# A change to a kernel

A Trainium2 kernel in raw Bass. Each change is traced through the code before it is run; then its result is given, and at the end why.

## The inputs

From the reference program:

~~~python
kernel_name = 'mk_early_fusion_d1_tok_img768_r4_7822e2'
~~~

The reference program's inputs, by name, type and shape:

~~~text
x: float32 [32, 3, 224, 224]
txt: float32 [32, 128, 192]
L0_tok_W_lin: float32 [192, 768]
L0_tok_b_lin: float32 [192]
L0_tok_cls_token: float32 [1, 192]
L0_attn_qkv_w: float32 [3, 192, 192]
L0_attn_c_proj_w: float32 [192, 192]
L0_ffn_shared_gate: float32 [192, 384]
L0_ffn_shared_up: float32 [192, 384]
L0_ffn_shared_down: float32 [384, 192]
L0_ffn_routed_gate: float32 [3, 192, 384]
L0_ffn_routed_up: float32 [3, 192, 384]
L0_ffn_routed_down: float32 [3, 384, 192]
L0_ffn_router_w: float32 [192, 3]
L0_ffn_routing_bias: float32 [3]
~~~

## The kernel

This version passes the check below. Parts that the changes do not touch are left out, as marked.

~~~python
from contextlib import ExitStack
import concourse.bass as bass
from concourse import mybir
F32 = mybir.dt.float32
F32R = mybir.dt.float32r
I32 = mybir.dt.int32
ALU = mybir.AluOpType
ACT = mybir.ActivationFunctionType
AX_X = mybir.AxisListType.X
BATCH, CHANNELS, IMAGE = 32, 3, 224
GRID = 14
PATCH = IMAGE // GRID
PATCH_DIM = CHANNELS * PATCH * PATCH
PATCHES = GRID * GRID
TXT, DIM = 128, 192
HEADS, HEAD_DIM = 12, 16
EXPERTS, INNER = 3, 384
FFNS = EXPERTS + 1
TOKENS = 1 + PATCHES + TXT
LN_EPS, RMS_EPS, ATTN_SCALE = 1e-5, 1.1920928955078125e-07, 0.12
RSQRT_MAGIC = 0x5F3759DF
RSQRT_STEPS = 11
P = 128
H = 64
KT = PATCH_DIM // P
TILES = 3
SEEN = 1 + PATCHES
# ... lines 28 to 31 left out
COLS = 2 * P + COLS2
COLS1 = COLS - P
TILE_AT = [0, P, 2 * P]
TILE_COLS = [P, P, COLS2]
QK = 2 * DIM
REST = DIM - P
WIDE = DIM + REST
BLOCKS = DIM // H
PAIRS = HEADS // 2
GROUP = 4
GROUPS = HEADS // GROUP
SLOT = 32
HALF_V = DIM // 2
QV = DIM + HALF_V
P_LAST = COLS
P_MID = COLS + COLS2
P_COLS = P_MID + COLS1
W_QKV, W_PROJ = 0, 3 * DIM
W_ROWS = 4 * DIM
R_COLS = EXPERTS + EXPERTS % 2
CHUNKS = INNER // P
UNITS = FFNS * CHUNKS
SUMS = 2 * FFNS
SPLIT_AT = [0, 4, 8, 10, 11, 12]
QKV_BANK = [6, 0, 2]
N2_BANK = [3, 0, 1]
VALUE_BANK = [2, 3, 0]
KEEP_BANK = [6, 7, 2, 5]
XT_BANK, YT_BANK, EMBED_BANK, ROUTER_BANK, ROUTE_BANK, PROJ_BANK = 6, 4, 2, 0, 1, 0
SPLIT_PARTS = len(SPLIT_AT) - 1
class Signal:
    def __init__(self, sem, per_batch):
        self.sem, self.per_batch = sem, per_batch
    def at(self, batch, count):
        return self.per_batch * batch + count
def later(batch):
    return not (isinstance(batch, int) and batch == 0)
def build(nc, xp, txt, w_tok, bias, cls, w_a, w_b, w_ffn, w_route, w_down, b_router, rot_cos, rot_sin,
          mask, identity, out):
    with ExitStack() as ctx:
        def sb(name, shape, dt=F32):
            return ctx.enter_context(nc.sbuf_tensor(name, shape, dt))
        def signal(name, per_batch):
            return Signal(ctx.enter_context(nc.semaphore(name)), per_batch)
        def f32(view):
            return view.bitcast(F32)
        ident = sb("ident", [P, P])
        ident_r = sb("ident_r", [P, P], F32R)
        bias_rows = sb("bias_rows", [P, 2, DIM])
        router_bias = sb("router_bias", [R_COLS, 1])
        cos_t = sb("cos_t", [P, TILES, 2 * HEAD_DIM])
        sin_t = sb("sin_t", [P, TILES, HEAD_DIM])
# ... lines 84 to 89 left out
        wf = sb("wf", [P, UNITS, BLOCKS, 2, P], F32R)
        wr = sb("wr", [P, BLOCKS, R_COLS], F32R)
        w_down_s = sb("w_down_s", [P, UNITS, DIM])
        x_s = sb("x_s", [P, KT, SEEN])
# ... lines 94 to 96 left out
        rstd = sb("rstd", [P, 4, TILES])
        rows = sb("rows", [P, TILES, BLOCKS, 2, H])
        xt = sb("xt", [P, 4, COLS], F32R)
        rms = sb("rms", [P, 4, TILES * 2 * HEADS])
        rotated = sb("rotated", [P, TILES * 2 * HEADS, HEAD_DIM])
# ... lines 102 to 105 left out
        residual = sb("residual", [P, TILES, DIM])
        qt = sb("qt", [P, PAIRS, COLS], F32R)
        kt = sb("kt", [P, PAIRS, COLS], F32R)
        probs = sb("probs", [P, HEADS, P_COLS])
        y_cols = sb("y_cols", [P, GROUPS, COLS])
        y_wide = sb("y_wide", [P, TILES, WIDE])
        row_sum = sb("row_sum", [P, TILES, HEADS])
        h1 = sb("h1", [P, TILES, DIM])
        stats2 = sb("stats2", [P, TILES, 6])
        mean_var2 = sb("mean_var2", [P, TILES, 2])
        rstd2 = sb("rstd2", [P, 4, TILES])
        xt2 = sb("xt2", [P, BLOCKS, 2, COLS], F32R)
        route_e = sb("route_e", [P, COLS])
        route = sb("route", [P, 8, TILES, EXPERTS])
        tanh_g = sb("tanh_g", [P, 2, COLS])
        gated = sb("gated", [P, 2, COLS])
        ht = sb("ht", [P, UNITS, COLS])
        o = sb("o", [P, TILES, DIM])
        squares = sb("squares", [P, TILES * QK])
        wide = rows[:].rearrange("p t b a d -> p t (b a d)")[:, :, 0:WIDE]
        ps = ctx.enter_context(nc.psum_tensor("ps", [P, 8, 512], F32))
        GATE, UP = (2, 4, 6), (3, 5, 7)
        s_const = ctx.enter_context(nc.semaphore("constants_loaded"))
        s_tok = ctx.enter_context(nc.semaphore("embed_weights_loaded"))
        s_rows = ctx.enter_context(nc.semaphore("raw_rows_loaded"))
        s_ffn = [ctx.enter_context(nc.semaphore(f"raw_ffn_{j}_loaded")) for j in range(SPLIT_PARTS)]
        s_down = ctx.enter_context(nc.semaphore("raw_down_loaded"))
        s_rows_split = ctx.enter_context(nc.semaphore("rows_split"))
        s_ffn_split = ctx.enter_context(nc.semaphore("ffn_split"))
        s_clear = ctx.enter_context(nc.semaphore("buffers_cleared"))
        s_power = ctx.enter_context(nc.semaphore("power_kept"))
        s_halve = ctx.enter_context(nc.semaphore("down_halved"))
# ... lines 138 to 167 left out
        xt2_hi = signal("xt2_hi", BLOCKS)
        route_exp = signal("route_exp", 1)
# ... lines 170 to 180 left out
        kt_kept = signal("kt_kept", GROUPS)
# ... lines 182 to 188 left out
        xt2_lo = signal("xt2_lo", BLOCKS)
        route_seen = signal("route_seen", 1)
# ... lines 191 to 197 left out
        pick_chain = signal("pick_chain", 7)
        def shaped(view, dims, offset=0):
            return bass.AP(view.tensor, view.offset + offset, [list(view.ap[0]), *dims])
        def accumulator(e, t):
            return ps[0:TILE_COLS[t], (6 if e == 1 else 4) + t // 2, (t % 2) * DIM:(t % 2 + 1) * DIM]
        def split_part(split, high):
            s = 0 if high == (split is q_split) else 1
            return shaped(split[:], [[4 * HEAD_DIM, TILES * PAIRS], [4, HEAD_DIM], [1, 2]], 2 * s)
        def rotated_part(a):
            return shaped(rotated[:], [[2 * HEAD_DIM, TILES * PAIRS], [2, HEAD_DIM], [1, 2]],
                          a * TILES * DIM)
        def qkv_part(t, at, width):
            return ps[:, QKV_BANK[t]:QKV_BANK[t] + 2, at:at + width]
# ... lines 211 to 217 left out
        def turns(engine, turn, last=BATCH - 2):
            with engine.Fori(2, last) as i:
                turn(i, True, True, True, True)
            for i in range(last, BATCH + 1):
                turn(i, i + 2 < BATCH, i + 1 < BATCH, i < BATCH, True)
        def first_turns(turn):
            turn(-1, True, True, False, False)
            turn(0, True, True, True, False)
            turn(1, True, True, True, True)
        @block.sync
        def _(sp):
# ... lines 229 to 247 left out
            def double_rows(m, kept):
                done = qk_doubled[m].sem
                sp.dma_start(f32(qt[1 - kept:P:2, m, :]), f32(qt[kept:P:2, m, :])).then_inc(done, 16)
                sp.dma_start(f32(kt[1 - kept:P:4, m, :]), f32(kt[kept + 2:P:4, m, :])).then_inc(done, 16)
                sp.dma_start(f32(kt[3 - kept:P:4, m, :]), f32(kt[kept:P:4, m, :])).then_inc(done, 16)
            def turn(i, E, L, A, F):
                b0, b1, b2, b3 = i + 2, i + 1, i, i - 1
                if L:
                    if A:
                        sp.wait_ge(h1_ready.sem, h1_ready.at(b2, 1))
                    sp.wait_ge(h0_ready.sem, h0_ready.at(b1, 2))
                    sp.wait_ge(txt_loaded.sem, txt_loaded.at(b1, 32))
# ... lines 260 to 268 left out
                if L:
                    for g in range(GROUPS):
                        sp.wait_ge(qt_kept.sem, qt_kept.at(b1, g + 1))
                        sp.wait_ge(kt_kept.sem, kt_kept.at(b1, g + 1))
                        double_rows(2 * g, 0)
                        double_rows(2 * g + 1, 1)
                if F:
                    sp.wait_ge(summed.sem, summed.at(b3, SUMS))
                    sp.dma_start(out[b3, 0:2 * P, :].rearrange("(t p) d -> p t d", p=P), o[:, 0:2, :]).then_inc(stored.sem, 16)
                    sp.dma_start(out[b3, 2 * P:TOKENS, :], o[0:REAL2, 2, :]).then_inc(stored.sem, 16)
            sp.wait_ge(embedded.sem, embedded.at(0, 1))
            sp.dma_start(x_s[:], xp[1]).then_inc(x_loaded.sem, 16)
# ... lines 281 to 284 left out
        def _(pe):
            def mm(dst, lhs, rhs, first, last):
                return nc.tensor.matmul(dst, lhs, rhs, start=first, stop=last)
            def turned(dst, src, n):
                return nc.tensor.transpose(dst, src, ident[0:n, 0:n])
            def tile_cols(t):
                return slice(TILE_AT[t], TILE_AT[t] + TILE_COLS[t])
            def split_by_rows(dst, act_t, cols, w0, w1):
                w = slice(w0, w1)
                dst = dst[0:cols.stop - cols.start]
                mm(dst, act_t[:, 0, cols], wa_hi[:, w], True, False)
                mm(dst, act_t[:, 0, cols], wa_lo[:, w], False, False)
                mm(dst, act_t[:, 1, cols], wa_hi[:, w], False, False)
                mm(dst, act_t[:, 2, cols], wb[:, w], False, False)
                return mm(dst, act_t[:, 3, cols], wb[:, w], False, True)
            def turn_wide(half, wide, bank, done):
                for t in range(TILES):
                    n = TILE_COLS[t]
                    last = turned(ps[:, bank + half, tile_cols(t)], wide[0:n, t, half * P:half * P + P], n)
                last.then_inc(done.sem, 1)
            def embed(b):
                pe.wait_ge(x_loaded.sem, x_loaded.at(b, 16))
                for t, n in enumerate((P, SEEN1)):
                    for j in range(KT):
                        last = mm(ps[0:n, EMBED_BANK, t * DIM:(t + 1) * DIM], x_s[:, j, t * P:t * P + n],
                                  w_tok_s[:, j, :], j == 0, j == KT - 1)
                last.then_inc(embedded.sem, 1)
            def unit(k, b, L, A):
                if k == 0:
                    pe.wait_ge(xt2_hi.sem, xt2_hi.at(b, BLOCKS))
                    pe.wait_ge(xt2_lo.sem, xt2_lo.at(b, BLOCKS))
                    if L:
                        pe.wait_ge(h0_ready.sem, h0_ready.at(b + 2, 2))
                    if A:
                        pe.wait_ge(qt_kept.sem, qt_kept.at(b + 1, 2))
                elif k == 1:
                    if later(b):
                        pe.wait_ge(summed.sem, summed.at(b - 1, SUMS))
                elif k == 2:
                    if A:
                        pe.wait_ge(qt_kept.sem, qt_kept.at(b + 1, GROUPS))
                        pe.wait_ge(kt_kept.sem, kt_kept.at(b + 1, GROUPS))
                else:
                    pe.wait_ge(h_ready.sem, h_ready.at(b, k - 2))
                for j in range(BLOCKS):
                    for w, x in ((0, 0), (0, 1), (1, 0)):
                        first, last = j + w + x == 0, j == BLOCKS - 1 and w == 1
                        mm(ps[:, GATE[k % 3], 0:COLS], wf[0:H, k, j, w, :], xt2[0:H, j, x, :], first, last)
                        done = mm(ps[:, UP[k % 3], 0:COLS], wf[H:P, k, j, w, :], xt2[H:P, j, x, :], first, last)
                done.then_inc(unit_done.sem, 1)
            def score(n, b, F):
                p = n // 2
                if n:
                    pe.wait_ge(exp_done.sem, exp_done.at(b, n))
                elif F:
                    pe.wait_ge(route_seen.sem, route_seen.at(b - 1, 1))
                if n % 2 == 0:
                    pe.wait_ge(qk_doubled[p].sem, qk_doubled[p].at(b, 48))
                for j in range(2):
                    r = slice(H * j, H * j + H)
                    if n % 2 == 0:
                        mm(ps[:, j, 0:COLS], kt[r, p, 0:P], qt[r, p, :], True, True)
                    else:
                        last = mm(ps[:, j, 0:COLS1], kt[r, p, P:2 * P], qt[r, p, P:COLS], True, True)
                if n % 2 == 0:
                    for j in range(2):
                        r = slice(H * j, H * j + H)
                        last = mm(ps[0:COLS2, j, P_LAST:P_MID], kt[r, p, tile_cols(2)], qt[r, p, tile_cols(2)], True, True)
                last.then_inc(score_done.sem, 1)
            def value(g, b, F):
                if g == 0:
                    pe.wait_ge(v_kept.sem, v_kept.at(b, TILES))
                    if F:
                        pe.wait_ge(h_ready.sem, h_ready.at(b - 1, UNITS - 2))
                elif g == 2:
                    pe.wait_ge(exp_done.sem, exp_done.at(b, 2 * PAIRS))
                pe.wait_ge(masked.sem, masked.at(b, 4 * g + 4))
# ... lines 362 to 369 left out
            def norm1_turn(b, F):
                pe.wait_ge(n1_applied.sem, n1_applied.at(b, 1))
                if F:
                    pe.wait_ge(h_ready.sem, h_ready.at(b - 2, UNITS))
                for half in range(2):
                    turn_wide(half, wide, XT_BANK, n1_turned)
            def y_to_rows(b):
                pe.wait_ge(y_kept.sem, y_kept.at(b, GROUPS))
                for t in range(TILES):
                    n = TILE_COLS[t]
                    for g in range(GROUPS):
                        last = turned(ps[0:n, t, g * P:(g + 1) * P], y_cols[:, g, tile_cols(t)], P)
                last.then_inc(y_turned.sem, 1)
            def project_qkv(t, b, A):
                if t == 0:
                    pe.wait_ge(xt_hi.sem, xt_hi.at(b, 2))
                    pe.wait_ge(xt_lo.sem, xt_lo.at(b, 2))
                    if A:
                        pe.wait_ge(y_ready.sem, y_ready.at(b - 1, 1))
                split_by_rows(ps[:, QKV_BANK[t], 0:QV], xt, tile_cols(t), W_QKV, W_QKV + QV)
                split_by_rows(ps[:, QKV_BANK[t] + 1, 0:QV], xt, tile_cols(t), W_QKV + QV,
                              W_QKV + 2 * QV).then_inc(qkv_done.sem, 1)
            def y_to_cols(b, F):
                pe.wait_ge(y_ready.sem, y_ready.at(b, 1))
                if F:
                    pe.wait_ge(summed.sem, summed.at(b - 1, 2))
                for half in range(2):
                    turn_wide(half, y_wide, YT_BANK, yt_turned)
            def project_y(b):
                pe.wait_ge(yt_hi.sem, yt_hi.at(b, 2))
                pe.wait_ge(yt_lo.sem, yt_lo.at(b, 2))
                for t in range(TILES):
                    last = split_by_rows(ps[:, PROJ_BANK + t // 2, (t % 2) * DIM:(t % 2 + 1) * DIM], xt, tile_cols(t),
                                         W_PROJ, W_PROJ + DIM)
                    if t:
                        last.then_inc(proj_done.sem, 1)
            def norm2_turn(b):
                pe.wait_ge(n2_applied.sem, n2_applied.at(b, 1))
                for j in range(BLOCKS):
                    for t in range(TILES):
                        n = TILE_COLS[t]
                        x = rows[0:n, t, j].rearrange("p a d -> p (a d)")
                        last = turned(ps[:, N2_BANK[j], tile_cols(t)], x, n)
                    last.then_inc(n2_turned.sem, 1)
            def qk_turn(n, b, E):
                g, bank = n // 2, KEEP_BANK[n % 4]
                if n < 2:
                    pe.wait_ge(qk_lo.sem, qk_lo.at(b, n + 1))
                elif n == 2:
                    if E:
                        pe.wait_ge(h0_ready.sem, h0_ready.at(b + 1, 2))
                elif n == 4:
                    pe.wait_ge(qt_kept.sem, qt_kept.at(b, 1))
                elif n == 5:
                    pe.wait_ge(kt_kept.sem, kt_kept.at(b, 1))
                for t in range(TILES):
                    c, at = TILE_COLS[t], t * PAIRS + 2 * g
                    x = (q_split, k_split)[n % 2][0:c, at:at + 2].rearrange("p h d s b -> p (h d s b)")
                    last = nc.tensor.transpose(ps[:, bank, tile_cols(t)].bitcast(F32R), x, ident_r[0:c, 0:c])
                last.then_inc(qk_turned.sem, 1)
            def router(b):
                pe.wait_ge(xt2_hi.sem, xt2_hi.at(b, BLOCKS))
                pe.wait_ge(xt2_lo.sem, xt2_lo.at(b, BLOCKS))
                for j in range(BLOCKS):
                    for x in range(2):
                        last = mm(ps[0:R_COLS, ROUTER_BANK, 0:COLS], wr[:, j, :], xt2[:, j, x, :],
                                  j + x == 0, j + x == BLOCKS)
                last.then_inc(router_done.sem, 1)
            def route_turn(b):
                pe.wait_ge(route_exp.sem, route_exp.at(b, 1))
                for t in range(TILES):
                    n = TILE_COLS[t]
                    last = turned(ps[0:n, ROUTE_BANK, t * P:(t + 1) * P], route_e[:, tile_cols(t)], P)
                last.then_inc(route_turned.sem, 1)
            def down(e, t, b):
                if t == 0 and e == 0:
                    pe.wait_ge(h_ready.sem, h_ready.at(b, UNITS))
                for c in range(CHUNKS):
                    last = mm(accumulator(e, t), ht[:, CHUNKS * e + c, tile_cols(t)], w_down_s[:, CHUNKS * e + c, :],
                              c == 0, c == CHUNKS - 1)
                if t:
                    last.then_inc(down_done.sem, 1)
            def turn(i, E, L, A, F):
                b0, b1, b2, b3 = i + 2, i + 1, i, i - 1
                for k in range(UNITS):
                    if F:
                        unit(k, b3, L, A)
                    if A:
                        score(k, b2, F)
                if A:
                    for g in range(GROUPS):
                        value(g, b2, F)
                if F:
                    down(0, 0, b3)
                if A:
                    y_to_rows(b2)
                if L:
                    norm1_turn(b1, F)
                if F:
                    down(0, 1, b3)
                    down(0, 2, b3)
                if L:
                    for t in range(TILES):
                        project_qkv(t, b1, A)
                if A:
                    y_to_cols(b2, F)
                if F and L:
                    pe.wait_ge(squared.sem, squared.at(b1, 1))
                if F:
                    for t in range(TILES):
                        down(1, t, b3)
                if A and L:
                    pe.wait_ge(squared.sem, squared.at(b1, 2))
                if A:
                    project_y(b2)
                if F:
                    pe.wait_ge(summed.sem, summed.at(b3, 2))
                    for t in range(TILES):
                        down(2, t, b3)
                if L:
                    pe.wait_ge(squared.sem, squared.at(b1, 3))
                if E:
                    embed(b0)
                if A:
                    norm2_turn(b2)
                if F:
                    pe.wait_ge(summed.sem, summed.at(b3, 6))
                    down(3, 0, b3)
                    down(3, 1, b3)
                if L:
                    if F:
                        pe.wait_ge(summed.sem, summed.at(b3, 4))
                    for n in range(2 * GROUPS):
                        qk_turn(n, b1, E)
                if A:
                    router(b2)
                if F:
                    if L:
                        pe.wait_ge(kt_kept.sem, kt_kept.at(b1, 2))
                    down(3, 2, b3)
                if A:
                    route_turn(b2)
            pe.wait_ge(s_clear, 2)
            pe.wait_ge(s_tok, 16)
            embed(0)
            pe.wait_ge(s_const, 16 * 8)
            pe.wait_ge(s_rows_split, 6)
            pe.wait_ge(s_halve, 1)
            turn(-1, True, True, False, False)
            turn(0, True, True, True, False)
            pe.wait_ge(s_ffn_split, 2 * SPLIT_PARTS)
            pe.wait_ge(s_halve, 2)
            turn(1, True, True, True, True)
            turns(pe, turn)
        @block.scalar
        def _(act):
            def copy(dst, src):
                return nc.scalar.activation(dst, src, ACT.Copy)
            def scaled(dst, src, coef, t):
                return nc.scalar.activation(dst, src, ACT.Identity, bias=coef[:, 3, t:t + 1], scale=coef[:, 0, t:t + 1])
            def tanh(k, b):
                act.wait_ge(unit_done.sem, unit_done.at(b, k + 1))
                if k >= 2:
                    act.wait_ge(gate_used.sem, gate_used.at(b, k - 1))
                nc.scalar.activation(tanh_g[:, k % 2, :], ps[:, GATE[k % 3], 0:COLS], ACT.Tanh,
                                     scale=0.5).then_inc(tanh_done.sem, 1)
            def exp(n, b):
                p = 2 * (n // 2)
                act.wait_ge(score_done.sem, score_done.at(b, n + 1))
                if n % 2 == 0:
                    dst, src = probs[:, p:p + 2, 0:P_MID], ps[:, 0:2, 0:P_MID]
                else:
                    dst, src = probs[:, p:p + 2, P_MID:P_COLS], ps[:, 0:2, 0:COLS1]
                nc.scalar.activation(dst, src, ACT.Exp, scale=ATTN_SCALE).then_inc(exp_done.sem, 1)
            def keep_high(h, dst, bank, turned, b, done):
                act.wait_ge(turned.sem, turned.at(b, h + 1))
                copy(dst, ps[:, bank, 0:COLS]).then_inc(done.sem, 1)
            def turn(i, E, L, A, F):
                b0, b1, b2, b3 = i + 2, i + 1, i, i - 1
# ... lines 549 to 563 left out
                if A:
                    for g in range(GROUPS):
                        act.wait_ge(value_done.sem, value_done.at(b2, g + 1))
                        copy(y_cols[:, g, :], ps[:, VALUE_BANK[g], 0:COLS]).then_inc(y_kept.sem, 1)
                if L:
                    for h in range(2):
                        keep_high(h, xt[:, 2 * h, :], XT_BANK + h, n1_turned, b1, xt_hi)
                    for t in range(TILES):
                        act.wait_ge(qkv_done.sem, qkv_done.at(b1, t + 1))
                        raw_qk = shaped(rotated[:], [[TILES * DIM, 2], [1, DIM]], t * DIM)
                        copy(raw_qk, qkv_part(t, 0, DIM)).then_inc(qk_kept.sem, 1)
                        copy(v_ones[:, :, t, :, 0:HEAD_DIM],
                             qkv_part(t, DIM, HALF_V).rearrange("p a (h d) -> p a h d", d=HEAD_DIM)).then_inc(v_kept.sem, 1)
                        sq = shaped(squares[:], [[TILES * DIM, 2], [1, DIM]], t * DIM)
                        nc.scalar.activation(sq, qkv_part(t, 0, DIM), ACT.Square,
                                             scale=HEAD_DIM ** -0.5).then_inc(squared.sem, 1)
                if A:
                    for h in range(2):
                        keep_high(h, xt[:, 2 * h, :], YT_BANK + h, yt_turned, b2, yt_hi)
                    act.wait_ge(n2_ready.sem, n2_ready.at(b2, 1))
                    for t in range(TILES):
                        twice = shaped(h1[:], [[H, BLOCKS], [0, 2], [1, H]], t * DIM)
                        last = scaled(rows[:, t], twice, rstd2, t)
                    last.then_inc(n2_applied.sem, 1)
                if L:
                    for a, split in enumerate((q_split, k_split)):
                        act.wait_ge(rot_ready.sem, rot_ready.at(b1, a + 1))
                        copy(split_part(split, True), rotated_part(a)).then_inc(qk_hi.sem, 1)
                if A:
                    for j in range(BLOCKS):
                        keep_high(j, xt2[:, j, 0, :], N2_BANK[j], n2_turned, b2, xt2_hi)
                if L:
                    for g in range(GROUPS):
                        act.wait_ge(qk_turned.sem, qk_turned.at(b1, 2 * g + 1))
                        twice = shaped(ps[:], [[0, 2], [1, COLS]], KEEP_BANK[2 * g % 4] * 512)
                        copy(qt[:, 2 * g:2 * g + 2, :], twice).then_inc(qt_kept.sem, 1)
                if A:
                    act.wait_ge(router_done.sem, router_done.at(b2, 1))
                    nc.scalar.activation(route_e[0:R_COLS, :], ps[0:R_COLS, ROUTER_BANK, 0:COLS], ACT.Exp, scale=-1.0,
                                         bias=router_bias[:, 0:1]).then_inc(route_exp.sem, 1)
            act.wait_ge(s_halve, 1)
            first_turns(turn)
            turns(act, turn)
        @block.gpsimd
        def _(pool):
            def mask_last(p, b):
                pool.wait_ge(exp_done.sem, exp_done.at(b, 2 * p + 1))
                d = probs[0:REAL2, 2 * p:2 * p + 2, P_LAST:P_MID]
                nc.gpsimd.tensor_tensor(d, d, shaped(causal[0:REAL2], [[0, 2], [1, COLS2]]), ALU.mult).then_inc(masked.sem, 1)
            def mask_full(p, b):
                pool.wait_ge(exp_done.sem, exp_done.at(b, 2 * p + 2))
                d = shaped(probs[:], [[P_COLS, 2], [P_MID, 2], [1, P]], 2 * p * P_COLS)
                nc.gpsimd.tensor_tensor(d, d, shaped(causal[:], [[0, 2], [0, 2], [1, P]]), ALU.mult).then_inc(masked.sem, 1)
            def inverse_root(b, moments, mv, coef, root, ready):
                pool.wait_ge(moments.sem, moments.at(b, 1))
                nc.gpsimd.tensor_tensor(coef[:, 1, :], mv[:, :, 1], power[:, 0, :], ALU.add).then_inc(root.sem, 1)
                pool.wait_ge(root.sem, root.at(b, 1))
                nc.gpsimd.tensor_tensor(coef[:, 0, :], coef[:, 1, :], power[:, 1, :], ALU.pow).then_inc(root.sem, 1)
                pool.wait_ge(root.sem, root.at(b, 2))
                nc.gpsimd.tensor_tensor(coef[:, 2, :], mv[:, :, 0], coef[:, 0, :], ALU.mult).then_inc(root.sem, 1)
                pool.wait_ge(root.sem, root.at(b, 3))
                nc.gpsimd.tensor_tensor(coef[:, 3, :], coef[:, 2, :], power[:, 2, :], ALU.mult).then_inc(ready.sem, 1)
            def turn(i, E, L, A, F):
                for p in range(PAIRS):
                    if A:
                        mask_last(p, i)
                        mask_full(p, i)
                    if L and p == 1:
                        inverse_root(i + 1, n1_moments, mean_var, rstd, n1_root, n1_ready)
                if A:
                    inverse_root(i, n2_moments, mean_var2, rstd2, n2_root, n2_ready)
# ... lines 635 to 640 left out
        def _(dve):
            v = nc.vector
            def gate(k, b):
                dve.wait_ge(tanh_done.sem, tanh_done.at(b, k + 1))
                v.scalar_tensor_tensor(out=gated[:, k % 2, :], in0=tanh_g[:, k % 2, :], scalar=1.0,
                                       in1=ps[:, GATE[k % 3], 0:COLS], op0=ALU.add, op1=ALU.mult).then_inc(gate_used.sem, 1)
            def up(k, b):
                dve.wait_ge(gate_used.sem, gate_used.at(b, k + 1))
                v.tensor_tensor(ht[:, k, :], gated[:, k % 2, :], ps[:, UP[k % 3], 0:COLS], ALU.mult).then_inc(h_ready.sem, 1)
            def sum_up(n, b):
                e = n // 2
                dve.wait_ge(down_done.sem, down_done.at(b, n + 1))
                if n == 0 and later(b):
                    dve.wait_ge(stored.sem, stored.at(b - 1, 32))
                if e:
                    dve.wait_ge(summed.sem, summed.at(b, n - 1))
                for t in ((0, 1), (2,))[n % 2]:
                    c, d = TILE_COLS[t], accumulator(e, t)
                    if e == 0:
                        last = v.tensor_tensor(o[0:c, t, :], d, h1[0:c, t, :], ALU.add)
                    else:
                        last = v.scalar_tensor_tensor(out=o[0:c, t, :], in0=d, scalar=route[0:c, 6, t, e - 1:e],
                                                      in1=o[0:c, t, :], op0=ALU.mult, op1=ALU.add)
                last.then_inc(summed.sem, 1)
            def embed_sum(b):
                dve.wait_ge(embedded.sem, embedded.at(b, 1))
                if later(b):
                    dve.wait_ge(res_copied.sem, res_copied.at(b - 1, 16))
                    dve.wait_ge(n1_applied.sem, n1_applied.at(b - 1, 1))
                for t, n in enumerate((P, SEEN1)):
                    v.tensor_tensor(h0[0:n, t, :], ps[0:n, EMBED_BANK, t * DIM:(t + 1) * DIM],
                                    bias_rows[0:n, t, :], ALU.add).then_inc(h0_ready.sem, 1)
            def moments(x, st, chain, b, coef, mv, done):
                for t in range(TILES):
                    last = v.bn_stats(st[:, t, :], x[:, t, :])
                last.then_inc(chain.sem, 1)
                dve.wait_ge(chain.sem, chain.at(b, 1))
                v.tensor_copy(coef[:, 2, 0:1], st[:, 0, 0:1])
                for t in range(TILES):
                    last = v.bn_aggr(mv[:, t, :], st[:, t, :])
                last.then_inc(done.sem, 1)
            def keep_low(h, dst, hi, bank, high, b, low):
                dve.wait_ge(high.sem, high.at(b, h + 1))
                v.tensor_tensor(dst, ps[:, bank, 0:COLS], f32(hi), ALU.subtract).then_inc(low.sem, 1)
            half = HEAD_DIM // 2
            def rotate(t, b):
                rot = shaped(rotated[:], [[TILES * DIM, 2], [2 * HEAD_DIM, PAIRS], [1, 2 * HEAD_DIM]], t * DIM)
                dve.wait_ge(qk_kept.sem, qk_kept.at(b, t + 1))
                for a in range(2):
                    s = shaped(sin_t[:], [[0, 2], [0, PAIRS], [1, half]], t * HEAD_DIM + a * half)
                    cross = shaped(crossed[:], [[TILES * DIM // 2, 2], [HEAD_DIM, PAIRS], [1, half]],
                                   t * DIM // 2 + a * half)
                    v.tensor_tensor(cross, rot[:, :, :, HEAD_DIM * (1 - a):HEAD_DIM * (1 - a) + half], s,
                                    ALU.mult).then_inc(rot_crossed.sem, 1)
                c = shaped(cos_t[:], [[0, 2], [0, PAIRS], [1, 2 * HEAD_DIM]], t * 2 * HEAD_DIM)
                dve.wait_ge(rot_crossed.sem, rot_crossed.at(b, 2 * t + 2))
                v.tensor_tensor(rot, rot, c, ALU.mult).then_inc(rot_scaled.sem, 1)
            def rms_sum(b):
                dve.wait_ge(squared.sem, squared.at(b, TILES))
                src = shaped(squares[:], [[2 * HEAD_DIM, TILES * HEADS], [1, 2], [2, HEAD_DIM]])
                dst = shaped(rms[:, 1, :], [[2, TILES * HEADS], [1, 2]])
                v.tensor_reduce(dst, src, AX_X, ALU.add).then_inc(rms_chain.sem, 1)
            def rotate_add(b):
                r = shaped(rotated[:], [[2 * HEAD_DIM, TILES * HEADS], [HEAD_DIM, 2], [1, half]])
                cr = shaped(crossed[:], [[HEAD_DIM, TILES * HEADS], [half, 2], [1, half]])
                dve.wait_ge(rot_scaled.sem, rot_scaled.at(b, TILES))
                v.tensor_tensor(r, r, cr, ALU.add).then_inc(rot_added.sem, 1)
            def rms_step(n, b):
                x, y, tmp = rms[:, 1, :], rms[:, 0, :], rms[:, 2, :]
                dve.wait_ge(rms_chain.sem, rms_chain.at(b, n + 1))
                if n == 0:
                    last = v.tensor_scalar(x, x, RMS_EPS, None, ALU.add)
                elif n == 1:
                    last = v.tensor_scalar(y.bitcast(I32), x.bitcast(I32), 1, None, ALU.logical_shift_right)
                elif n == 2:
                    last = v.tensor_scalar(y.bitcast(I32), y.bitcast(I32), -1.0, float(RSQRT_MAGIC), ALU.mult, ALU.add)
                elif n % 3 == 0:
                    last = v.tensor_tensor(tmp, y, y, ALU.mult)
                elif n % 3 == 1:
                    last = v.scalar_tensor_tensor(out=tmp, in0=tmp, scalar=-0.5, in1=x, op0=ALU.mult, op1=ALU.mult)
                else:
                    last = v.scalar_tensor_tensor(out=y, in0=tmp, scalar=1.5, in1=y, op0=ALU.add, op1=ALU.mult)
                last.then_inc(rms_chain.sem, 1)
            def rms_scale(a, b):
                if a == 0:
                    dve.wait_ge(rot_added.sem, rot_added.at(b, 1))
                    dve.wait_ge(rms_chain.sem, rms_chain.at(b, 2 + RSQRT_STEPS))
                scale = shaped(rms[:, 0, :], [[2, TILES * PAIRS], [0, HEAD_DIM], [1, 2]], a * TILES * HEADS)
                v.tensor_tensor(rotated_part(a), rotated_part(a), scale, ALU.mult).then_inc(rot_ready.sem, 1)
            def low_part(a, b):
                dve.wait_ge(qk_hi.sem, qk_hi.at(b, a + 1))
                split = (q_split, k_split)[a]
                v.tensor_tensor(split_part(split, False), rotated_part(a), f32(split_part(split, True)),
                                ALU.subtract).then_inc(qk_lo.sem, 1)
            def keep_k(g, b):
                dve.wait_ge(qk_turned.sem, qk_turned.at(b, 2 * g + 2))
                twice = shaped(ps[:], [[0, 2], [1, COLS]], KEEP_BANK[(2 * g + 1) % 4] * 512)
                v.tensor_copy(kt[:, 2 * g:2 * g + 2, :], twice).then_inc(kt_kept.sem, 1)
            def divide_rows(b):
                dve.wait_ge(y_turned.sem, y_turned.at(b, 1))
                yr = ps[:, 0:TILES, 0:QK].rearrange("p t (h s) -> p t h s", h=HEADS)
                v.reciprocal(row_sum[:, 0:2, :], yr[:, 0:2, :, HEAD_DIM]).then_inc(row_chain.sem, 1)
                v.reciprocal(row_sum[0:COLS2, 2, :], yr[0:COLS2, 2, :, HEAD_DIM]).then_inc(row_chain.sem, 1)
                dve.wait_ge(row_chain.sem, row_chain.at(b, 2))
                for at, first in ((0, 0), (DIM, P // HEAD_DIM)):
                    n = HEADS - first
                    last = v.tensor_tensor(y_wide[:, :, at:at + n * HEAD_DIM].rearrange("p t (h d) -> p t h d", h=n),
                                           yr[:, :, first:HEADS, 0:HEAD_DIM],
                                           shaped(row_sum[:], [[HEADS, TILES], [1, n], [0, HEAD_DIM]], first), ALU.mult)
                last.then_inc(y_ready.sem, 1)
            def add_residual(b):
                dve.wait_ge(res_copied.sem, res_copied.at(b, 16))
                dve.wait_ge(proj_done.sem, proj_done.at(b, 1))
                v.tensor_tensor(h1[:, 0:2].rearrange("p t d -> p (t d)"), ps[:, PROJ_BANK, 0:QK],
                                residual[:, 0:2].rearrange("p t d -> p (t d)"), ALU.add)
                dve.wait_ge(proj_done.sem, proj_done.at(b, 2))
                v.tensor_tensor(h1[:, 2], ps[:, PROJ_BANK + 1, 0:DIM], residual[:, 2], ALU.add).then_inc(h1_ready.sem, 1)
            def route_sum(b):
                dve.wait_ge(route_turned.sem, route_turned.at(b, 1))
                e = shaped(ps[:], [[P, TILES], [1, EXPERTS]], ROUTE_BANK * 512)
                v.tensor_scalar(route[:, 1], e, 1.0, None, ALU.add).then_inc(route_seen.sem, 1)
            def route_pick(n, b):
                s = [route[:, 2, :, e] for e in range(EXPERTS)]
                keep = [route[:, 3, :, e] for e in range(EXPERTS)]
                m = [route[:, 4, :, e] for e in range(EXPERTS)]
                if n == 0:
                    dve.wait_ge(route_seen.sem, route_seen.at(b, 1))
                    last = v.reciprocal(route[:, 2], route[:, 1])
                else:
                    dve.wait_ge(pick_chain.sem, pick_chain.at(b, n))
                if n == 1:
# ... lines 772 to 774 left out
                    last = v.tensor_tensor(keep[1], s[1], s[2], ALU.is_ge)
                elif n == 2:
                    v.tensor_tensor(keep[0], s[0], m[0], ALU.is_ge)
                    v.tensor_tensor(keep[1], keep[1], m[1], ALU.max)
                    last = v.tensor_tensor(keep[2], s[2], m[2], ALU.is_gt)
                elif n == 3:
                    last = v.tensor_tensor(route[:, 5], route[:, 2], route[:, 3], ALU.mult)
                elif n == 4:
                    last = v.tensor_reduce(route[:, 4, :, 0], route[:, 5], AX_X, ALU.add)
                elif n == 5:
                    last = v.reciprocal(route[:, 4, :, 1], route[:, 4, :, 0])
                elif n == 6:
                    total = shaped(route[:, 4, :, 1:2], [[EXPERTS, TILES], [0, EXPERTS]])
                    last = v.tensor_tensor(route[:, 6], route[:, 5], total, ALU.mult)
                last.then_inc(pick_chain.sem, 1)
            def turn(i, E, L, A, F):
                b0, b1, b2, b3 = i + 2, i + 1, i, i - 1
                if F and later(b3):
                    sum_up(6, b3 - 1)
                    sum_up(7, b3 - 1)
                for k in range(UNITS):
                    if F:
                        gate(k, b3)
                        up(k, b3)
                    if k == 1 and L:
                        dve.wait_ge(txt_loaded.sem, txt_loaded.at(b1, 32))
                        dve.wait_ge(h0_ready.sem, h0_ready.at(b1, 2))
                        moments(h0, stats, stats_chain, b1, rstd, mean_var, n1_moments)
                if F:
                    for n in range(7):
                        route_pick(n, b3)
                if A:
                    divide_rows(b2)
                if L:
                    for h in range(2):
                        keep_low(h, xt[:, 2 * h + 1, :], xt[:, 2 * h, :], XT_BANK + h, xt_hi, b1, xt_lo)
                if F:
                    sum_up(0, b3)
                    sum_up(1, b3)
                if L:
                    for t in range(TILES):
                        rotate(t, b1)
                if A:
                    for h in range(2):
                        keep_low(h, xt[:, 2 * h + 1, :], xt[:, 2 * h, :], YT_BANK + h, yt_hi, b2, yt_lo)
                if L:
                    rms_sum(b1)
                    for n in range(5):
                        rms_step(n, b1)
                if A:
                    add_residual(b2)
                    dve.wait_ge(h1_ready.sem, h1_ready.at(b2, 1))
                    moments(h1, stats2, stats2_chain, b2, rstd2, mean_var2, n2_moments)
                if L:
                    for n in range(5, 1 + RSQRT_STEPS):
                        rms_step(n, b1)
                    rotate_add(b1)
                    for a in range(2):
                        rms_scale(a, b1)
                if F:
                    for n in range(2, 6):
                        sum_up(n, b3)
                if L:
                    low_part(0, b1)
                    low_part(1, b1)
                if E:
                    embed_sum(b0)
                if A:
                    for j in range(BLOCKS):
                        keep_low(j, xt2[:, j, 1, :], xt2[:, j, 0, :], N2_BANK[j], xt2_hi, b2, xt2_lo)
                if L:
                    for g in range(GROUPS):
                        keep_k(g, b1)
                if A:
                    route_sum(b2)
            v.memset(h0[:], 0.0).then_inc(s_clear, 1)
            v.memset(ps[:], 0.0).then_inc(s_clear, 1)
            v.memset(v_ones[:], 1.0)
            v.memset(row_sum[:], 1.0)
            v.memset(route_e[:], 0.0)
            dve.wait_ge(s_const, 16 * 8)
            v.tensor_scalar(router_bias[:], router_bias[:], -1.0, None, ALU.mult)
            v.tensor_copy(ident_r[:], ident[:]).then_inc(s_halve, 1)
            embed_sum(0)
            dve.wait_ge(s_rows, 16 * 3)
            v.tensor_copy(wa_hi[:], raw_a).then_inc(s_rows_split, 1)
            v.tensor_copy(wb[:], raw_b).then_inc(s_rows_split, 1)
# ... lines 862 to 880 left out
def kernel(x, txt, L0_tok_W_lin, L0_tok_b_lin, L0_tok_cls_token, L0_attn_qkv_w, L0_attn_c_proj_w,
# ... lines 882 to 925 left out
    for name, a in sent.items():
        a = np.ascontiguousarray(a)
        arrays[f"in_{name}"] = a
        args[name] = nc.dram_tensor(f"in_{name}", a.shape, mybir.dt.from_np(a.dtype), kind="ExternalInput").ap()
    args["bias"] = args["bias"][0]
    out = nc.dram_tensor("out_0", (BATCH, TOKENS, DIM), F32, kind="ExternalOutput").ap()
# ... lines 932 to 935 left out
~~~

## The check

Each version is built for the chip and then run in the instruction-level simulator with its race detector on. The run must end, and the outputs must be finite and agree with the reference within bounds. A version can fail by a data race, a semaphore race, a deadlock, NaN or inf, wrong values, a read of memory that it has not written, or a refusal by the build. The simulator fills memory that was never written with NaN and refuses most reads of bytes that still belong to an earlier tile.

## Change 1, to the kernel above

~~~diff
--- before.py
+++ after.py
@@ -56,8 +56,8 @@
 QKV_BANK = [6, 0, 2]
 N2_BANK = [3, 0, 1]
 VALUE_BANK = [2, 3, 0]
-KEEP_BANK = [6, 7, 2, 5]
-XT_BANK, YT_BANK, EMBED_BANK, ROUTER_BANK, ROUTE_BANK, PROJ_BANK = 6, 4, 2, 0, 1, 0
+KEEP_BANK = [6, 7, 2, 3, 6, 7]
+XT_BANK, YT_BANK, EMBED_BANK, ROUTER_BANK, ROUTE_BANK, PROJ_BANK = 6, 4, 2, 0, 7, 0
 SPLIT_PARTS = len(SPLIT_AT) - 1
 class Signal:
     def __init__(self, sem, per_batch):
@@ -115,7 +115,7 @@
         mean_var2 = sb("mean_var2", [P, TILES, 2])
         rstd2 = sb("rstd2", [P, 4, TILES])
         xt2 = sb("xt2", [P, BLOCKS, 2, COLS], F32R)
-        route_e = sb("route_e", [P, COLS])
+        route_e = sb("route_e", [P, TILES * P])
         route = sb("route", [P, 8, TILES, EXPERTS])
         tanh_g = sb("tanh_g", [P, 2, COLS])
         gated = sb("gated", [P, 2, COLS])
@@ -317,6 +317,7 @@
                         pe.wait_ge(h0_ready.sem, h0_ready.at(b + 2, 2))
                     if A:
                         pe.wait_ge(qt_kept.sem, qt_kept.at(b + 1, 2))
+                        pe.wait_ge(kt_kept.sem, kt_kept.at(b + 1, 2))
                 elif k == 1:
                     if later(b):
                         pe.wait_ge(summed.sem, summed.at(b - 1, SUMS))
@@ -324,6 +325,7 @@
                     if A:
                         pe.wait_ge(qt_kept.sem, qt_kept.at(b + 1, GROUPS))
                         pe.wait_ge(kt_kept.sem, kt_kept.at(b + 1, GROUPS))
+                    pe.wait_ge(route_seen.sem, route_seen.at(b, 1))
                 else:
                     pe.wait_ge(h_ready.sem, h_ready.at(b, k - 2))
                 for j in range(BLOCKS):
@@ -337,7 +339,7 @@
                 if n:
                     pe.wait_ge(exp_done.sem, exp_done.at(b, n))
                 elif F:
-                    pe.wait_ge(route_seen.sem, route_seen.at(b - 1, 1))
+                    pe.wait_ge(route_exp.sem, route_exp.at(b - 1, 1))
                 if n % 2 == 0:
                     pe.wait_ge(qk_doubled[p].sem, qk_doubled[p].at(b, 48))
                 for j in range(2):
@@ -411,13 +413,16 @@
                         x = rows[0:n, t, j].rearrange("p a d -> p (a d)")
                         last = turned(ps[:, N2_BANK[j], tile_cols(t)], x, n)
                     last.then_inc(n2_turned.sem, 1)
-            def qk_turn(n, b, E):
-                g, bank = n // 2, KEEP_BANK[n % 4]
+            def qk_turn(n, b, E, A):
+                g, bank = n // 2, KEEP_BANK[n]
                 if n < 2:
                     pe.wait_ge(qk_lo.sem, qk_lo.at(b, n + 1))
                 elif n == 2:
                     if E:
                         pe.wait_ge(h0_ready.sem, h0_ready.at(b + 1, 2))
+                elif n == 3:
+                    if A:
+                        pe.wait_ge(xt2_lo.sem, xt2_lo.at(b - 1, 1))
                 elif n == 4:
                     pe.wait_ge(qt_kept.sem, qt_kept.at(b, 1))
                 elif n == 5:
@@ -438,8 +443,7 @@
             def route_turn(b):
                 pe.wait_ge(route_exp.sem, route_exp.at(b, 1))
                 for t in range(TILES):
-                    n = TILE_COLS[t]
-                    last = turned(ps[0:n, ROUTE_BANK, t * P:(t + 1) * P], route_e[:, tile_cols(t)], P)
+                    last = turned(ps[:, ROUTE_BANK, t * P:(t + 1) * P], route_e[:, t * P:(t + 1) * P], P)
                 last.then_inc(route_turned.sem, 1)
             def down(e, t, b):
                 if t == 0 and e == 0:
@@ -454,6 +458,10 @@
                 for k in range(UNITS):
                     if F:
                         unit(k, b3, L, A)
+                    if F and k == 0:
+                        if A:
+                            pe.wait_ge(kt_kept.sem, kt_kept.at(b2, GROUPS))
+                        route_turn(b3)
                     if A:
                         score(k, b2, F)
                 if A:
@@ -500,15 +508,11 @@
                     if F:
                         pe.wait_ge(summed.sem, summed.at(b3, 4))
                     for n in range(2 * GROUPS):
-                        qk_turn(n, b1, E)
+                        qk_turn(n, b1, E, A)
+                if F:
+                    down(3, 2, b3)
                 if A:
                     router(b2)
-                if F:
-                    if L:
-                        pe.wait_ge(kt_kept.sem, kt_kept.at(b1, 2))
-                    down(3, 2, b3)
-                if A:
-                    route_turn(b2)
             pe.wait_ge(s_clear, 2)
             pe.wait_ge(s_tok, 16)
             embed(0)
@@ -595,11 +599,11 @@
                 if L:
                     for g in range(GROUPS):
                         act.wait_ge(qk_turned.sem, qk_turned.at(b1, 2 * g + 1))
-                        twice = shaped(ps[:], [[0, 2], [1, COLS]], KEEP_BANK[2 * g % 4] * 512)
+                        twice = shaped(ps[:], [[0, 2], [1, COLS]], KEEP_BANK[2 * g] * 512)
                         copy(qt[:, 2 * g:2 * g + 2, :], twice).then_inc(qt_kept.sem, 1)
                 if A:
                     act.wait_ge(router_done.sem, router_done.at(b2, 1))
-                    nc.scalar.activation(route_e[0:R_COLS, :], ps[0:R_COLS, ROUTER_BANK, 0:COLS], ACT.Exp, scale=-1.0,
+                    nc.scalar.activation(route_e[0:R_COLS, 0:COLS], ps[0:R_COLS, ROUTER_BANK, 0:COLS], ACT.Exp, scale=-1.0,
                                          bias=router_bias[:, 0:1]).then_inc(route_exp.sem, 1)
             act.wait_ge(s_halve, 1)
             first_turns(turn)
@@ -683,6 +687,8 @@
                 dve.wait_ge(high.sem, high.at(b, h + 1))
                 v.tensor_tensor(dst, ps[:, bank, 0:COLS], f32(hi), ALU.subtract).then_inc(low.sem, 1)
             half = HEAD_DIM // 2
+            def norm2_low(j, b):
+                keep_low(j, xt2[:, j, 1, :], xt2[:, j, 0, :], N2_BANK[j], xt2_hi, b, xt2_lo)
             def rotate(t, b):
                 rot = shaped(rotated[:], [[TILES * DIM, 2], [2 * HEAD_DIM, PAIRS], [1, 2 * HEAD_DIM]], t * DIM)
                 dve.wait_ge(qk_kept.sem, qk_kept.at(b, t + 1))
@@ -734,7 +740,7 @@
                                 ALU.subtract).then_inc(qk_lo.sem, 1)
             def keep_k(g, b):
                 dve.wait_ge(qk_turned.sem, qk_turned.at(b, 2 * g + 2))
-                twice = shaped(ps[:], [[0, 2], [1, COLS]], KEEP_BANK[(2 * g + 1) % 4] * 512)
+                twice = shaped(ps[:], [[0, 2], [1, COLS]], KEEP_BANK[2 * g + 1] * 512)
                 v.tensor_copy(kt[:, 2 * g:2 * g + 2, :], twice).then_inc(kt_kept.sem, 1)
             def divide_rows(b):
                 dve.wait_ge(y_turned.sem, y_turned.at(b, 1))
@@ -792,6 +798,8 @@
                 if F and later(b3):
                     sum_up(6, b3 - 1)
                     sum_up(7, b3 - 1)
+                if F:
+                    route_sum(b3)
                 for k in range(UNITS):
                     if F:
                         gate(k, b3)
@@ -828,25 +836,27 @@
                 if L:
                     for n in range(5, 1 + RSQRT_STEPS):
                         rms_step(n, b1)
+                if F:
+                    for n in range(2, 6):
+                        sum_up(n, b3)
+                if L:
                     rotate_add(b1)
                     for a in range(2):
                         rms_scale(a, b1)
-                if F:
-                    for n in range(2, 6):
-                        sum_up(n, b3)
-                if L:
                     low_part(0, b1)
                     low_part(1, b1)
                 if E:
                     embed_sum(b0)
                 if A:
-                    for j in range(BLOCKS):
-                        keep_low(j, xt2[:, j, 1, :], xt2[:, j, 0, :], N2_BANK[j], xt2_hi, b2, xt2_lo)
-                if L:
-                    for g in range(GROUPS):
-                        keep_k(g, b1)
-                if A:
-                    route_sum(b2)
+                    norm2_low(0, b2)
+                if L:
+                    keep_k(0, b1)
+                if A:
+                    norm2_low(1, b2)
+                    norm2_low(2, b2)
+                if L:
+                    keep_k(1, b1)
+                    keep_k(2, b1)
             v.memset(h0[:], 0.0).then_inc(s_clear, 1)
             v.memset(ps[:], 0.0).then_inc(s_clear, 1)
             v.memset(v_ones[:], 1.0)
~~~

### Trace

**Step 1. Hunks.**
1. `KEEP_BANK` becomes [6,7,2,3,6,7], so n=3 moves from bank 5 to bank 3. `ROUTE_BANK` moves from 1 to 7.
2. `route_e` grows to [128, 384].
3. `unit(0)` gains `kt_kept` ≥ at(b+1,2). `unit(2)` gains `route_seen` ≥ at(b,1).
4. `score(0)` waits on `route_exp` instead of `route_seen`.
5. `qk_turn` indexes `KEEP_BANK[n]`; n=3 waits `xt2_lo` at(b-1,1).
6. `route_turn` transposes three full 128×128 blocks.
7. PE turn: `route_turn(b3)` follows `unit(0)`. `down(3,2)` precedes `router` and loses its `kt_kept` wait.
8. ACT: bank index; Exp writes `route_e[0:R_COLS, 0:COLS]`.
9. DVE: `route_sum(b3)` moves to the start of the turn, `sum_up(2..5)` moves before `rotate_add`, `norm2_low` and `keep_k` interleave.

**Step 2. Shapes.** `KEEP_BANK[n]` for n=0..5 gives 6,7,2,3,6,7. ACT reads indices 0,2,4 (banks 6,2,6) and DVE reads 1,3,5 (banks 7,3,7), matching the writes. `route_turn` writes 384 fp32 columns, inside one 512-column bank. `v.memset(route_e[:], 0.0)` covers all 384 columns and precedes the `s_halve` increment on DVE. Columns past COLS stay 0, so those rows give 1.0 in `route[:, 1]`, which is finite. SBUF growth is under 256 bytes per partition. PE writes PSUM and DVE reads it, both legal.

**Step 3. Bank 7 before `route_turn`.** Is the last reader finished? The last user is `qk_turn(5)` of batch i in turn i-1, read by `keep_k(2)`. The new wait `kt_kept.at(b2, GROUPS)` covers it: 6 in turn 1, 96 in turn 31. In turn 32 A is false. Batch 31's keeps ran in turn 30 and the turn 31 wait already covered them. `down(1,2)` uses bank 6+1=7 and is read by `sum_up(3)`, which precedes `keep_k` on DVE; in turns without L, `summed.at(b3, 6)` in the PE turn covers it. `route_exp.at(b3,1)` orders the read of `route_e`.

**Step 4. Bank 7 after `route_turn`.** `unit(2)` writes UP[2]=7 and now waits `route_seen.at(b,1)`, raised by `route_sum`. `unit(0)` uses banks 2,3 and `unit(1)` uses 4,5, so neither touches it. The next overwrite of `route_e` is the Exp for batch i, behind `router_done` of a later matmul than `route_turn(b3)`. The Trainium skill, page "TensorE: Matmul & The Clock Gate", states that matmuls start and end in program order, which closes this.

**Step 5. Banks 0 and 1 at `score(0)`.** Bank 0 held the router logits, read by the Exp: `route_exp.at(b-1,1)` covers that. Banks 0 and 1 also held `N2_BANK[1]` and `[2]`, read by `norm2_low`. `router` waits `xt2_hi` and `xt2_lo` at BLOCKS before writing, and `unit(0)` repeats those waits. In turn 0 F is false and no router has run. Nothing is left open here.

**Step 6. Bank 3 for `qk_turn(3)`.** `N2_BANK[0]`=3 is written by `norm2_turn(b2)`, read by ACT `keep_high(0)`, then by `norm2_low(0)`. With b=b1, b-1=b2, so the wait is `xt2_lo.at(b2,1)`: 1 in turn 0, 4 in turn 1. That increment follows DVE's wait on `xt2_hi`, so both readers are done. In turn -1 A is false and bank 3 has no such reader. `keep_k(1)` then reads bank 3; the next writer is `unit(0)` (UP[0]=3), which waits `kt_kept.at(b+1,2)`: 5 in turn 1. In turn 0 no unit runs, and the next writer is `value(1)` (VALUE_BANK[1]=3). It follows `score(4)`, waiting `qk_doubled[2]`, whose DMAs SP issues after `kt_kept.at(b1, 2)`. That chain orders it.

**Step 7. The removed wait before `down(3,2)`.** `accumulator(3,2)` is bank 4+1=5. The old wait protected `keep_k(1)` reading bank 5, which no keep uses now. The earlier user is `down(2,2)`, read by `sum_up(5)`, count 6, and `pe.wait_ge(summed.at(b3, 6))` stands before `down(3,0)`. The reader `sum_up(7)` waits `down_done` count 8; the order of `down` calls is unchanged, so the counts hold. `unit(1)` rewrites banks 4,5 after `summed.at(b-1, SUMS)`.

**Step 8. Deadlock at the end of a turn?** DVE order: `low_part` ×2, `embed_sum`, `norm2_low(0)`, `keep_k(0)`, `norm2_low(1,2)`, `keep_k(1,2)`. PE n=0,1 need `qk_lo`, n=2 needs `embed_sum`, n=3 needs `norm2_low(0)`, which needs only ACT's `keep_high(0)` after `norm2_turn`. `keep_k(0)` needs `qk_turned` 2, available. n=5 needs `keep_k(0)`. `router` needs `norm2_low(2)`, which precedes `keep_k(1)`. ACT does all `keep_high` before the `qt` copies. Moved `sum_up(2..5)` needs `down(1)` and `down(2)`, which wait on `squared` and `summed` 2 only, both earlier than `rotate_add`. The graph is acyclic.

**Step 9. Deadlock at the start of a turn?** DVE runs `sum_up(6,7)`, then `route_sum(b3)`, which needs `route_turn`. PE reaches it after `unit(0)`, whose waits (`xt2`, `h0_ready.at(b+2,2)`, `qt_kept`, `kt_kept`) are all raised in the previous turn. `gate(0)` follows. `unit(2)` finds `route_seen` raised before `gate(0)`. In turn 32, `route_turn(31)` needs the Exp from turn 31, where A is true. F holds for turns 1..32, giving 32 increments for batches 0..31, one per batch as `signal("route_seen", 1)` states. The ACT loop over tanh and exp is left out.

**Step 10. DVE neighbours and SBUF.** `route_sum(b3)` writes `route[:, 1]`. Its earlier reader is `route_pick(0)` of the previous batch, finished by the `pick_chain` waits that follow it. `sum_up(6,7)` just before reads slot 6, other bytes. `route_pick(0)` waits `route_seen`. `rms_scale(0)` keeps its waits on `rot_added` and `rms_chain`; `low_part` waits `qk_hi`. `rotate_add` waits `rot_scaled`.

**Step 11. Concurrent readers of one bank.** The Trainium skill, page "PSUM — Partial Sum Buffer", counts read against read as a collision. Between `route_turn` and `unit(2)`, bank 7 is read by DVE only; tanh reads GATE banks 2,4,6. ACT's `qt` copies read 6,2,6 while DVE reads 3,7,0,1. Bank 2's `embed_sum` read is covered by the n=2 wait; when E is false no embed runs. No pair meets.

**Step 12. Semaphore races.** Each new wait is on a counter raised by a single engine through compute instructions, so each value has one source. DMA waits are unchanged. `keep_k` overwrites `kt` no earlier than `qk_turned`, behind the turn's scores on PE.

**Step 13. Weighing.** No certain fault is found. The riskiest new access is `route_turn` writing bank 7, closed before by `kt_kept.at(b2, GROUPS)` and after by `route_seen.at(b, 1)` in `unit(2)`. Second is `qk_turn(3)` in bank 3, closed by `xt2_lo.at(b - 1, 1)`. The forecast is a pass.

Verdict before the run: it passes the check (chance of passing: 82 in 100).

### Result

The version passed the check. It also gave the right result on a Trainium2 chip.

## Why change 1 passed

A near version produced NaN or inf:

~~~text
NonfiniteError: route has 1 nonfinite elements, 0.26041666666666663%
~~~

From that version to this one:

~~~diff
--- before.py
+++ after.py
@@ -116,5 +116,5 @@
         rstd2 = sb("rstd2", [P, 4, TILES])
         xt2 = sb("xt2", [P, BLOCKS, 2, COLS], F32R)
-        route_e = sb("route_e", [P, COLS])
+        route_e = sb("route_e", [P, TILES * P])
         route = sb("route", [P, 8, TILES, EXPERTS])
         tanh_g = sb("tanh_g", [P, 2, COLS])
@@ -444,6 +444,5 @@
                 pe.wait_ge(route_exp.sem, route_exp.at(b, 1))
                 for t in range(TILES):
-                    n = TILE_COLS[t]
-                    last = turned(ps[0:n, ROUTE_BANK, t * P:(t + 1) * P], route_e[:, tile_cols(t)], P)
+                    last = turned(ps[:, ROUTE_BANK, t * P:(t + 1) * P], route_e[:, t * P:(t + 1) * P], P)
                 last.then_inc(route_turned.sem, 1)
             def down(e, t, b):
@@ -605,5 +604,5 @@
                 if A:
                     act.wait_ge(router_done.sem, router_done.at(b2, 1))
-                    nc.scalar.activation(route_e[0:R_COLS, :], ps[0:R_COLS, ROUTER_BANK, 0:COLS], ACT.Exp, scale=-1.0,
+                    nc.scalar.activation(route_e[0:R_COLS, 0:COLS], ps[0:R_COLS, ROUTER_BANK, 0:COLS], ACT.Exp, scale=-1.0,
                                          bias=router_bias[:, 0:1]).then_inc(route_exp.sem, 1)
             act.wait_ge(s_halve, 1)
~~~

The weakest place is `route_sum`. Its view `shaped(ps[:], [[P, TILES], [1, EXPERTS]], ROUTE_BANK * 512)` reads all 128 partitions for every tile, and `route_pick` takes reciprocals over all of them. The deciding rule comes from the code and the message: padding rows are computed too, and a nonfinite element that `route_pick` reads in `route` stops the run.

The passing version writes every partition with `turned(ps[:, ROUTE_BANK, t * P:(t + 1) * P], route_e[:, t * P:(t + 1) * P], P)`. The Exp writes only `0:COLS`, so the other columns keep the zeros of `v.memset(route_e[:], 0.0)` and padding rows become 1.0.

The near version wrote `ps[0:n, ...]`, so tile 2's partitions from `COLS2` upward kept bank 7's earlier contents, in most turns the `k_split` transposes of `qk_turn(5)`. The message's share is 1 in 384 = 128 × `TILES`, likely one column view of `route` after a reciprocal of zero; the instruction is not named.

The original kernel has the same partial write. No printed line protects it: bank 1 held `norm2_turn` leftovers, which stayed finite in its run. `sum_up` reads only `route[0:c, ...]`, so those rows likely never reach `out`; the near version on a chip is not run.

The trace in hindsight. The forecast was right. Step 2 decided it: "those rows give 1.0 in `route[:, 1]`". It never quoted `route_sum`'s 128-partition read, and step 13 ranked bank 7's ordering as riskiest without naming stale padding rows.

Step 8 is false in "wait on `squared` and `summed` 2 only": `down(2, t)` also stands behind `project_y`, which waits `yt_hi` and `yt_lo` at 2. Both are raised before the moved `sum_up`, so no cycle forms.

Step 2's size bound rested on the unprinted `COLS2`, step 6's turn 0 writer on the left-out body of `value`, and step 9 on the left-out ACT loop. The run ended without race or deadlock, which settles those for the check.

To carry over. When a partly written PSUM result moves to another bank, compare the partitions written with the partitions its reader covers. Follow the leftover rows through every later reciprocal.
